# A change to a kernel

A Trainium2 kernel in Tile for eight cores. Each change is traced through the code before it is run; then its result is given, and at the end why.

## The inputs

From the reference program:

~~~python
kernel_name = 'mk_prb_d1_jaxref_r8_c470a9'
~~~

The reference program's inputs, by name, type and shape, before any split over the cores:

~~~text
L0_attn_x: bfloat16 [16, 512, 128]
L0_attn_Wq: bfloat16 [128, 1024]
L0_attn_Wk: bfloat16 [128, 1024]
L0_attn_Wv: bfloat16 [128, 1024]
L0_attn_Wo: bfloat16 [1024, 128]
L0_attn_bo: bfloat16 [128]
L0_attn_rel_pos_bias: bfloat16 [16, 128]
L0_ffn_wqkv: bfloat16 [2, 128, 1536]
L0_ffn_q_scale: bfloat16 [2, 64]
L0_ffn_k_scale: bfloat16 [2, 64]
L0_ffn_wo: bfloat16 [2, 512, 128]
L0_ffn_ln_g: bfloat16 [2, 128]
L0_ffn_ln_b: bfloat16 [2, 128]
L0_ffn_w1: bfloat16 [2, 128, 682]
L0_ffn_b1: bfloat16 [2, 682]
L0_ffn_w2: bfloat16 [2, 341, 128]
L0_ffn_b2: bfloat16 [2, 128]
~~~

## The kernel

This version passes the check below.

~~~python
import numpy as np
import ml_dtypes
from concourse import mybir
import concourse.bass as bass
from concourse.libnrt import PhysicalAddress, get_dma_mask_from_physical, logical_to_physical_core_id
A = mybir.AluOpType
AF = mybir.ActivationFunctionType
BF = mybir.dt.bfloat16
F32 = mybir.dt.float32
NEG = -1e30
RLO, RHI = 1e-30, 1e20
def input_shard_spec():
    return {"L0_attn_x": (("core_a", "core_b", "hbm"), None, None)}
def _consts():
    c = {}
    c["ident"] = np.eye(128)
    c["center"] = np.eye(128) - 1.0 / 128
    c["mean"] = np.full((128, 128), 1.0 / 128)
    r = np.arange(128)[:, None] - 64
    q = np.arange(64)[None, :]
    ok = (r <= q) & (q <= r + 64)
    m = np.where(ok, 0.0, NEG)
    m0 = np.where(ok & (r >= 0), 0.0, NEG)
    c["mask"] = np.concatenate([m0] + [m] * 7, axis=1)
    sel = np.zeros((128, 4, 128))
    for j in range(4):
        for p in range(128):
            for o in range(128):
                if o // 8 == j * 4 + p // 32:
                    sel[p, j, o] = 1.0
    c["sel"] = sel.reshape(128, 512)
    n, dh = 512, 64
    half_idx = np.arange(0, dh, 2, dtype=np.float32)
    inv_freq = (1.0 / 10000.0 ** (half_idx / dh)).astype(np.float32)
    t = np.arange(n, dtype=np.float32)
    fr = t[:, None] * inv_freq[None, :]
    base = (half_idx + 0.4 * dh) / (1.4 * dh)
    power = (t - n // 2) / 32.0
    sc = base[None, :] ** power[:, None]
    cos, sin = np.cos(fr), np.sin(fr)
    for nm, a in (("cq", cos * sc), ("sq", sin * sc), ("ck", cos / sc), ("sk", sin / sc)):
        c[nm] = np.tile(a.T, (4, 1))
    offs, parts, o = {}, [], 0
    for k, v in c.items():
        offs[k] = (o, v.shape[1])
        parts.append(v)
        o += v.shape[1]
    return offs, np.concatenate(parts, axis=1).astype(ml_dtypes.bfloat16)
def _maskq():
    qq = np.arange(64)[:, None]
    r = np.arange(128)[None, :] - 64
    ok = (r <= qq) & (qq <= r + 64)
    m = np.where(ok, 0.0, NEG)
    m0 = np.where(ok & (r >= 0), 0.0, NEG)
    top = np.concatenate([m0, m, m, m], axis=1)
    bot = np.concatenate([m, m, m, m], axis=1)
    return np.concatenate([top, bot], axis=0).astype(ml_dtypes.bfloat16)
def kernel(tc, ins, outs):
    nc = tc.nc
    out = outs[0]
    x = ins["L0_attn_x"]
    offs, cnp = _consts()
    cdram = nc.inline_tensor(cnp, name="kconst")
    mqdram = nc.inline_tensor(_maskq(), name="kmaskq")
    NC = cnp.shape[1]
    SMALL = offs["cq"][0]
    from contextlib import ExitStack
    with ExitStack() as es:
        cp = es.enter_context(tc.sbuf_pool(name="const", bufs=1))
        wp = es.enter_context(tc.sbuf_pool(name="work", bufs=2))
        pA = es.enter_context(tc.psum_pool(name="psA", bufs=4))
        pF = es.enter_context(tc.psum_pool(name="psF", bufs=2))
        cur = [0]
        def atile(shape=(128, 512), dt=F32):
            return pA.tile([*shape], dt, name="a", tag="a")
        def ftile(shape=(128, 512), dt=F32):
            return pF.tile([*shape], dt, name=f"f{cur[0]}", tag=f"f{cur[0]}")
        def nosync(frm, to):
            tc.add_manual_dep(frm, to.name, mybir.DependencyInfo(mybir.DependencyClass.NoSync, mybir.DependencyReason.DATA), reason="table order")
        def act(*a, **k):
            i = nc.scalar.activation(*a, **k)
            ins = getattr(i, "ins", i)
            return ins
        pes = ExitStack()
        pp = pes.enter_context(tc.sbuf_pool(name="pro", bufs=1))
        nc.scalar.preload_act_table_set("natural_log_exp_and_others")
        xt = pp.tile([128, 8, 128], BF, name="xt")
        nc.sync.dma_start(out=xt[:].rearrange("p (b m) c -> p b m c", b=2), in_=x[:, :, :].rearrange("b (p m) c -> p b m c", m=4))
        cs = cp.tile([128, SMALL], BF, name="cs")
        ct = pp.tile([128, NC - SMALL], BF, name="ct")
        nc.scalar.dma_start(out=cs[:, :SMALL], in_=cdram[:, :SMALL])
        def C(k):
            o, n = offs[k]
            return cs[:, o:o + n] if o < SMALL else ct[:, o - SMALL:o - SMALL + n]
        zt = cp.tile([128, 128], BF, name="zt")
        nc.vector.memset(zt[:], 0.0)
        wup = atile()
        for _ in range(9):
            nc.tensor.matmul(wup[:].rearrange("p (k f) -> p k f", k=4), zt[:], zt[:].unsqueeze(1).to_broadcast([128, 4, 128]), start=True, stop=True)
        wraw = []
        wvf = []
        for l in range(2):
            wraw.append(pp.tile([128, 1024], BF, name=f"wraw{l}"))
            wvf.append(cp.tile([128, 512], BF, name=f"wvf{l}"))
        wq = cp.tile([128, 1024], BF, name="wq")
        wk = cp.tile([128, 1024], BF, name="wk")
        wv = cp.tile([128, 1024], BF, name="wv")
        nc.sync.dma_start(out=wraw[0][:], in_=ins["L0_ffn_wqkv"][0, :, 0:1024])
        nc.scalar.dma_start(out=wv[:], in_=ins["L0_attn_Wv"][:, :])
        nc.sync.dma_start(out=wvf[0][:], in_=ins["L0_ffn_wqkv"][0, :, 1024:1536])
        nc.scalar.dma_start(out=wq[:], in_=ins["L0_attn_Wq"][:, :])
        nc.sync.dma_start(out=wk[:], in_=ins["L0_attn_Wk"][:, :])
        nc.sync.dma_start(out=ct[:], in_=cdram[:, SMALL:])
        rows = pp.tile([32, 128], BF, name="rows")
        nc.vector.memset(rows[:], 0.0)
        relb = cp.tile([16, 128], BF, name="relb")
        for ti, nm in enumerate(("L0_ffn_q_scale", "L0_ffn_k_scale")):
            src = ins[nm][:, :].rearrange("l (f d) -> (l f) d", f=2).unsqueeze(1).to_broadcast([4, 4, 32])
            nc.sync.dma_start(out=rows[ti * 4:ti * 4 + 4, :].rearrange("r (h d) -> r h d", h=4), in_=src)
        nc.sync.dma_start(out=rows[8:10, :], in_=ins["L0_ffn_ln_g"][:, :])
        nc.sync.dma_start(out=rows[10:12, :], in_=ins["L0_ffn_ln_b"][:, :])
        nc.sync.dma_start(out=rows[12:14, :], in_=ins["L0_ffn_b2"][:, :])
        b1v = ins["L0_ffn_b1"][:, :].rearrange("l (a j) -> (l a) j", a=2)
        for k, n in enumerate((128, 128, 85)):
            nc.sync.dma_start(out=rows[14 + k * 4:18 + k * 4, 0:n], in_=b1v[:, k * 128:k * 128 + n])
        nc.sync.dma_start(out=relb[:], in_=ins["L0_attn_rel_pos_bias"][:, :])
        nc.sync.dma_start(out=wraw[1][:], in_=ins["L0_ffn_wqkv"][1, :, 0:1024])
        nc.sync.dma_start(out=wvf[1][:], in_=ins["L0_ffn_wqkv"][1, :, 1024:1536])
        w1a = pp.tile([128, 2, 682], BF, name="w1a")
        nc.sync.dma_start(out=w1a[:], in_=ins["L0_ffn_w1"][:, :, :].rearrange("l p c -> p l c"))
        w1s = [w1a[:, 0], w1a[:, 1]]
        wo2, w2s = [], []
        for l in range(2):
            t = cp.tile([128, 4, 128], BF, name=f"wo2{l}")
            nc.sync.dma_start(out=t[:], in_=ins["L0_ffn_wo"][l, :, :].rearrange("(k p) c -> p k c", p=128))
            wo2.append(t)
            t = cp.tile([128, 3, 128], BF, name=f"w2{l}")
            nc.sync.dma_start(out=t[:, 0:2, :], in_=ins["L0_ffn_w2"][l, 0:256, :].rearrange("(k p) c -> p k c", p=128))
            nc.sync.dma_start(out=t[:85, 2, :], in_=ins["L0_ffn_w2"][l, 256:341, :])
            w2s.append(t)
        wo = cp.tile([128, 8, 128], BF, name="wo")
        nc.sync.dma_start(out=wo[:], in_=ins["L0_attn_Wo"][:, :].rearrange("(k p) c -> p k c", p=128))
        bob = cp.tile([128, 2, 128], BF, name="bob")
        nc.sync.dma_start(out=bob[:, 0, :], in_=ins["L0_attn_bo"][:].partition_broadcast(128))
        nc.sync.dma_start(out=bob[:, 1, :], in_=ins["L0_ffn_b2"][1, :].partition_broadcast(128))
        GW = [512, 512]
        gath = [nc.dram_tensor(f"gath{b}", [8, 128, GW[b]], BF) for b in range(2)]
        xcopy = nc.dram_tensor("xcopy", [128, 1024], BF)
        gx = nc.dram_tensor("gx", [8, 128, 1024], BF)
        def zero_gath(b, after):
            flat = gath[b][:, :, :].flatten()
            i = nc.sync.dma_start(out=flat[0:524288].rearrange("(q k f) -> q k f", q=128, f=128), in_=zt[:].unsqueeze(1).to_broadcast([128, 32, 128]))
            nosync(getattr(i, "ins", i), getattr(after, "ins", after))
        ident = C("ident")
        eps5 = cp.tile([128, 1], F32, name="eps5")
        nc.vector.memset(eps5[:], 1e-5)
        eps30 = cp.tile([128, 1], F32, name="eps30")
        nc.vector.memset(eps30[:], 1e-30)
        st = cp.tile([128, 8, 6], F32, name="st")
        mv = cp.tile([128, 8, 2], F32, name="mv")
        lv = cp.tile([128, 8], F32, name="lv")
        rs = cp.tile([128, 8], F32, name="rs")
        xn = pp.tile([128, 8, 128], BF, name="xn")
        xnT = cp.tile([128, 1024], BF, name="xnT")
        hT0 = cp.tile([128, 2, 512], BF, name="hT")
        nc.gpsimd.memset(hT0[64:128, :, 0:1], 0.0)
        def input_norm(b):
            ts = range(b * 4, b * 4 + 4)
            for t in ts:
                nc.vector.bn_stats(out=st[:, t, :], in_=xt[:, t, :])
            for t in ts:
                nc.vector.bn_aggr(out=mv[:, t, :], in_=st[:, t, :])
            act(lv[:, b * 4:b * 4 + 4], mv[:, b * 4:b * 4 + 4, 1], AF.Ln, bias=eps5[:, 0:1])
            act(rs[:, b * 4:b * 4 + 4], lv[:, b * 4:b * 4 + 4], AF.Exp, scale=-0.5)
            for t in ts:
                nc.vector.tensor_scalar(out=xn[:, t, :], in0=xt[:, t, :], scalar1=mv[:, t, 0:1], scalar2=rs[:, t:t + 1],
                                        op0=A.subtract, op1=A.mult)
            xnp = ftile([128, 512], BF)
            for t in ts:
                nc.tensor.transpose(xnp[:, (t - b * 4) * 128:(t - b * 4 + 1) * 128], xn[:, t, :], ident)
            nc.vector.tensor_copy(xnT[:, b * 512:(b + 1) * 512].rearrange("c (p m) -> c p m", m=4), xnp[:].rearrange("c (m p) -> c p m", m=4))
            shift_into(hT0, xnT, b, nc.vector)
        def shift_into(dst, src, b, eng):
            eng.tensor_copy(dst[0:64, b, :], src[0:64, b * 512:(b + 1) * 512])
            eng.tensor_copy(dst[64:128, b, 1:512], src[64:128, b * 512:b * 512 + 511])
        HB = [(0, 128), (128, 128), (256, 85)]
        wqk = []
        tabs = []
        w1p = []
        b1p = []
        for l in range(2):
            wqk.append(cp.tile([128, 2, 2, 2, 128], BF, name=f"wqk{l}"))
            tabs.append(cp.tile([128, 2, 2, 2, 512], BF, name=f"tab{l}"))
        def permute_qk(l):
            for ty in range(2):
                for g in range(2):
                    nc.gpsimd.tensor_copy(
                        wqk[l][:, ty, g].rearrange("p f (h d) -> p f h d", h=4),
                        wraw[l][:, ty * 512 + g * 256:ty * 512 + g * 256 + 256].rearrange("p (h f d) -> p f h d", h=4, f=2))
        def tables(l, eng):
            tt = tabs[l]
            for ty, (cn, sn) in enumerate((("cq", "sq"), ("ck", "sk"))):
                ia, ib = ty * 4 + l * 2, ty * 4 + l * 2 + 1
                for k, nm, v, c in ((0, cn, cv, ia), (0, cn, cv, ib), (1, sn, ncv, ib), (1, sn, cv, ia)):
                    half = 1 if (k == 0) == (c == ib) else 0
                    eng.tensor_scalar(out=tt[:, ty, k, half, :], in0=C(nm), scalar1=v[:, c:c + 1], scalar2=None, op0=A.mult)
        permute_qk(0)
        input_norm(0)
        input_norm(1)
        KP = [cp.tile([128, 2, 2, 576], BF, name=f"KP{b}") for b in range(2)]
        QP = [cp.tile([128, 2, 2, 512], BF, name=f"QP{b}") for b in range(2)]
        VO = [cp.tile([128, 4, 8, 65], BF, name=f"VO{b}") for b in range(2)]
        VE = [cp.tile([128, 4, 8, 65], BF, name=f"VE{b}") for b in range(2)]
        VA = cp.tile([128, 8, 16, 65], BF, name="VA")
        for b in range(2):
            nc.gpsimd.memset(KP[b][:, :, :, 0:64], 0.0)
            nc.gpsimd.memset(VO[b][:, :, :, 64:65], 1.0)
            nc.gpsimd.memset(VE[b][0:64, 0, :, :], 0.0)
        nc.gpsimd.memset(VA[:, :, :, 64:65], 1.0)
        gT2 = cp.tile([128, 3, 2, 512], BF, name="gT")
        rcs = cp.tile([128, 64, 4], F32, name="rcs")
        guard = [False]
        def normalize(o, dst, k):
            rc = rcs[:, k, :].unsqueeze(2)
            nc.vector.reciprocal(rc, o[:, :, 64:65])
            nc.vector.tensor_tensor(out=dst, in0=o[:, :, 0:64], in1=rc.to_broadcast([128, 4, 64]), op=A.mult)
        rnd = {}
        def ffn_qkv(l, b):
            h = hT0[:, b, :]
            XS = {}
            SQS = {}
            for ty in range(2):
                for g in range(2):
                    X = wp.tile([128, 2, 512], BF, name="X", bufs=8)
                    SQ = wp.tile([128, 2, 512], BF, name="SQ", bufs=3)
                    XS[ty, g] = X
                    SQS[ty, g] = SQ
                    for f in range(2):
                        p = ftile()
                        nc.tensor.matmul(p[:], wqk[l][:, ty, g, f, :], h, start=True, stop=True)
                        if f and l == 0 and b == 0:
                            nc.vector.tensor_copy(X[:, f, :], p[:])
                        else:
                            act(X[:, f, :], p[:], AF.Copy)
                    nc.vector.tensor_tensor(out=SQ[:], in0=X[:], in1=X[:], op=A.mult)
                    yield
            pn = ftile()[:]
            i = 0
            for ty in range(2):
                for g in range(2):
                    for f in range(2):
                        nc.tensor.matmul(pn, C("sel")[:, (ty * 2 + g) * 128:(ty * 2 + g + 1) * 128], SQS[ty, g][:, f, :],
                                         start=(i == 0), stop=(i == 7))
                        i += 1
            yield
            act(pn, pn, AF.Ln, bias=eps30[:, 0:1])
            rn = wp.tile([128, 512], BF, name="rn", bufs=2)
            act(rn[:], pn, AF.Exp, scale=-0.5)
            nc.vector.tensor_scalar(out=rn[:], in0=rn[:], scalar1=1e12, scalar2=None, op0=A.min)
            RN = wp.tile([128, 4, 512], BF, name="RN", bufs=1)
            for j in range(4):
                rnd[l, b] = nc.sync.dma_start(out=RN[:, j, :], in_=rn[j * 32:j * 32 + 32:8, :].unsqueeze(1).to_broadcast([4, 32, 512]))
            for m in range(4):
                p = ftile()
                nc.tensor.matmul(p[:], h[:, m * 128:(m + 1) * 128], wvf[l][:], start=True, stop=True)
                act(VO[b][:, m, :, 0:64], p[:].rearrange("p (h d) -> p h d", h=8), AF.Copy)
                yield
            nc.sync.dma_start(out=VE[b][64:128, :], in_=VO[b][0:64, :])
            nc.sync.dma_start(out=VE[b][0:64, 1:4], in_=VO[b][64:128, 0:3])
            for g in range(2):
                for ty in range(2):
                    Xv = XS[ty, g][:]
                    XH = XS[ty, g]
                    eng = nc.gpsimd if g else nc.vector
                    nc.vector.tensor_tensor(out=XH[:], in0=Xv, in1=RN[:, ty * 2 + g:ty * 2 + g + 1, :].to_broadcast([128, 2, 512]), op=A.mult)
                    m1 = wp.tile([128, 2, 512], BF, name="m1", bufs=1)
                    m2 = wp.tile([128, 2, 512], BF, name=f"m2{g}", bufs=1)
                    nc.vector.tensor_tensor(out=m1[:], in0=XH[:], in1=tabs[l][:, ty, 0], op=A.mult)
                    eng.tensor_tensor(out=m2[:], in0=XH[:, ::-1, :], in1=tabs[l][:, ty, 1], op=A.mult)
                    dst = QP[b][:, g] if ty == 0 else KP[b][:, g, :, 64:576]
                    nc.vector.tensor_tensor(out=dst, in0=m1[:], in1=m2[:], op=A.add)
        def ffn_attn(l, b):
            O = wp.tile([128, 4, 512], BF, name="Of", bufs=2)
            Pj = {}
            def sim(g, hp):
                S = [ftile(), ftile()]
                for h in range(2):
                    nc.tensor.matmul(S[h][:], ident, C("mask"), start=True, stop=False)
                for w in range(8):
                    for f in range(2):
                        for hh in range(2):
                            h = hp * 2 + hh
                            nc.tensor.matmul(S[hh][:, w * 64:w * 64 + 64],
                                             KP[b][32 * h:32 * h + 32, g, f, w * 64:w * 64 + 128],
                                             QP[b][32 * h:32 * h + 32, g, f, w * 64:w * 64 + 64],
                                             start=False, stop=(f == 1 and w == 7), tile_position=(32 * h, 0))
                for hh in range(2):
                    P = wp.tile([128, 512], BF, name=f"Pf{b}", bufs=2)
                    act(P[:], S[hh][:], AF.Exp, scale=8.0)
                    Pj[g, hp, hh] = P
            def sim_max(g, hp):
                for hh in range(2):
                    h = hp * 2 + hh
                    S = ftile([128, 4, 128])
                    nc.tensor.matmul(S[:], ident, maskq, start=True, stop=False)
                    for w in range(8):
                        for f in range(2):
                            nc.tensor.matmul(S[(w % 2) * 64:(w % 2) * 64 + 64, w // 2, :],
                                             QP[b][32 * h:32 * h + 32, g, f, w * 64:w * 64 + 64],
                                             KP[b][32 * h:32 * h + 32, g, f, w * 64:w * 64 + 128],
                                             start=False, stop=(f == 1 and w >= 6), tile_position=(32 * h, (w % 2) * 64))
                    mx = wp.tile([128, 4, 1], F32, name="mx", bufs=2)
                    nc.vector.tensor_reduce(out=mx[:, :, 0], in_=S[:], op=A.max, axis=mybir.AxisListType.X)
                    nc.vector.tensor_tensor(out=S[:], in0=S[:], in1=mx[:].to_broadcast([128, 4, 128]), op=A.subtract)
                    E = wp.tile([128, 2, 512], BF, name="SQ", bufs=3)
                    act(E[:, 0, :], S[:].rearrange("p m k -> p (m k)"), AF.Exp, scale=8.0)
                    tp = ftile([128, 512], BF)
                    for m in range(4):
                        nc.tensor.transpose(tp[:, m * 128:(m + 1) * 128], E[:, 0, m * 128:(m + 1) * 128], ident)
                    P = wp.tile([128, 512], BF, name=f"Pf{b}", bufs=2)
                    nc.vector.tensor_copy(P[:], tp[:])
                    Pj[g, hp, hh] = P
            def pv(g, hp):
                for hh in range(2):
                    P = Pj.pop((g, hp, hh))
                    o_ = ftile()
                    nc.tensor.matmul(o_[:], ident, C("mask"), start=True, stop=True)
                    o = o_[:, 0:260].rearrange("p (m d) -> p m d", m=4)
                    hd = g * 4 + hp * 2 + hh
                    for w in range(8):
                        V = VE[b] if w % 2 == 0 else VO[b]
                        nc.tensor.matmul(o[(w % 2) * 64:(w % 2) * 64 + 64, w // 2, :], P[:, w * 64:w * 64 + 64],
                                         V[:, w // 2, hd, :], start=True, stop=True)
                    normalize(o, O[:, :, hd * 64:hd * 64 + 64], 32 + l * 16 + b * 8 + hd)
            js = [(g, hp) for g in range(2) for hp in range(2)]
            for j in js:
                (sim_max if guard[0] else sim)(*j)
                yield
                pv(*j)
                yield
            yield from ffn_o(l, b, O)
        def ffn_o(l, b, O):
            OT = O
            tps = [ftile([128, 2, 512], BF), ftile([128, 2, 512], BF)]
            for k in range(4):
                for m in range(4):
                    nc.tensor.transpose(tps[k // 2][:, k % 2, m * 128:(m + 1) * 128], O[:, m, k * 128:(k + 1) * 128], ident)
            nc.vector.tensor_copy(OT[:, 0:2, :], tps[0][:])
            act(OT[:, 2:4, :], tps[1][:], AF.Copy)
            yield
            y = ftile()[:]
            for k in range(4):
                nc.tensor.matmul(y, wo2[l][:, k, :], OT[:, k, :], start=(k == 0), stop=(k == 3))
            res = xnT if l == 0 else x2T[0]
            nc.vector.tensor_tensor(out=x1[:, b * 512:(b + 1) * 512], in0=y, in1=res[:, b * 512:(b + 1) * 512], op=A.add)
            shift_into(h20, x1, b, nc.vector)
            yield
        h20 = cp.tile([128, 2, 512], BF, name="h2")
        nc.gpsimd.memset(h20[64:128, :, 0:1], 0.0)
        hns = cp.tile([128, 2, 512], BF, name="hns")
        def ffn_ln(l, b):
            hc, va = ftile()[:], ftile()[:]
            nc.tensor.matmul(hc, C("center"), h20[:, b, :], start=True, stop=True)
            sq = wp.tile([128, 512], BF, name="lsq", bufs=1)
            act(sq[:], hc, AF.Square)
            nc.tensor.matmul(va, C("mean"), sq[:], start=True, stop=True)
            act(va, va, AF.Ln, bias=eps5[:, 0:1])
            rstd = wp.tile([128, 512], BF, name="rstd", bufs=1)
            act(rstd[:], va, AF.Exp, scale=-0.5)
            nc.vector.tensor_tensor(out=hns[:, b, :], in0=hc, in1=rstd[:], op=A.mult)
            yield
        def ffn_mlp(l, b):
            gp = None
            for k, (o, n) in enumerate(HB):
                pg = ftile()
                nc.tensor.matmul(pg[:n, :], w1p[l][:, 341 + o:341 + o + n], hns[:, b, :], start=True, stop=True)
                gi = act(gT2[:n, k, b, :], pg[:n, :], AF.Gelu, bias=b1p[l][:n, 3 + k:4 + k])
                if gp is not None:
                    nosync(gi, gp)
                gp = gi
            t = nc.scalar.preload_act_table_set("natural_log_exp_and_others")
            t = getattr(t, "ins", t)
            nosync(t, gi)
            yield
            for k, (o, n) in enumerate(HB):
                pa = ftile()
                nc.tensor.matmul(pa[:n, :], w1p[l][:, o:o + n], hns[:, b, :], start=True, stop=True)
                nc.vector.scalar_tensor_tensor(out=gT2[:n, k, b, :], in0=pa[:n, :], scalar=b1p[l][:n, k:k + 1], in1=gT2[:n, k, b, :],
                                               op0=A.add, op1=A.mult)
            yield
            if l == 0:
                y = ftile()[:]
                for k, (o, n) in enumerate(HB):
                    nc.tensor.matmul(y, w2s[l][:n, k, :], gT2[:n, k, b, :], start=(k == 0), stop=(k == 2))
                nc.vector.scalar_tensor_tensor(out=x2T[0][:, b * 512:(b + 1) * 512], in0=y, scalar=b2f[:, l:l + 1],
                                               in1=x1[:, b * 512:(b + 1) * 512], op0=A.add, op1=A.add)
                shift_into(hT0, x2T[0], b, nc.vector)
                yield
        def attn_v(t):
            for hf in range(2):
                p = atile()
                nc.tensor.matmul(p[:], xnT[:, t * 128:(t + 1) * 128], wv[:, hf * 512:(hf + 1) * 512], start=True, stop=True)
                act(VA[:, t, hf * 8:hf * 8 + 8, 0:64], p[:].rearrange("p (h d) -> p h d", h=8), AF.Copy)
        Ps = {}
        QKs = {}
        def attn_qk(b, pr):
            QK = wp.tile([128, 2, 512], BF, name="QK", bufs=2)
            QKs[b, pr] = QK
            for i, w in enumerate((wq, wk)):
                p = atile()
                nc.tensor.matmul(p[:], w[:, pr * 128:(pr + 1) * 128], xnT[:, b * 512:(b + 1) * 512], start=True, stop=True)
                if i:
                    act(QK[:, i, :], p[:], AF.Copy)
                else:
                    nc.vector.tensor_copy(QK[:, i, :], p[:])
        SEGS = [[(0, 512, 0)], [(1, 384, 0), (3, 128, 384)], [(2, 256, 0)]]
        def attn_s(b, pr, i):
            QK = QKs[b, pr]
            if i == 0:
                Ps[b, pr] = wp.tile([128, 2, 3, 512], BF, name="Pa", bufs=3)
            P = Ps[b, pr]
            S = [atile(), atile()]
            tot = 0
            for kb, n, o in SEGS[i]:
                tot += n
                for h in range(2):
                    nc.tensor.matmul(S[h][:, o:o + n], QK[64 * h:64 * h + 64, 1, kb * 128:(kb + 1) * 128],
                                     QK[64 * h:64 * h + 64, 0, kb * 128:kb * 128 + n], start=True, stop=True)
            for h in range(2):
                act(P[:, h, i, 0:tot], S[h][:, 0:tot], AF.Exp, scale=1.0 / 64)
            eb = EB[:, pr * 2:pr * 2 + 2, ::-1]
            nc.gpsimd.tensor_tensor(out=P[:, :, i, 0:256], in0=P[:, :, i, 0:256], in1=eb, op=A.mult)
            if i == 1:
                nc.gpsimd.tensor_tensor(out=P[:, :, 1, 384:512], in0=P[:, :, 1, 384:512], in1=EB[:, pr * 2:pr * 2 + 2, 255:127:-1], op=A.mult)
        def attn_s_max(b, pr):
            QK = QKs[b, pr]
            P = Ps[b, pr] = wp.tile([128, 2, 3, 512], BF, name="Pa", bufs=3)
            B = wp.tile([128, 2, 512], BF, name="X", bufs=8)
            nc.sync.dma_start(out=B[:], in_=bass.AP(tensor=bscr, offset=pr * 2 * 640, ap=[[1, 128], [640, 2], [1, 512]]))
            for h in range(2):
                for qt in range(4):
                    n = (qt + 1) * 128
                    S = atile()
                    nc.tensor.matmul(S[:, 0:n], QK[64 * h:64 * h + 64, 0, qt * 128:n], QK[64 * h:64 * h + 64, 1, 0:n], start=True, stop=False)
                    nc.tensor.matmul(S[:, 0:n], flip, B[:, h, 512 - n:512], start=False, stop=True)
                    mx = wp.tile([128, 4, 1], F32, name="mx", bufs=2)
                    nc.vector.tensor_reduce(out=mx[:, 0:1, 0], in_=S[:, 0:n], op=A.max, axis=mybir.AxisListType.X)
                    nc.vector.tensor_scalar(out=mx[:, 1, :], in0=mx[:, 0, :], scalar1=-1.0 / 64, scalar2=None, op0=A.mult)
                    E = wp.tile([128, 2, 512], BF, name="SQ", bufs=3)
                    act(E[:, 0, 0:n], S[:, 0:n], AF.Exp, scale=1.0 / 64, bias=mx[:, 1, :])
                    tp = atile([128, 512], BF)
                    for kb in range(qt + 1):
                        nc.tensor.transpose(tp[:, kb * 128:(kb + 1) * 128], E[:, 0, kb * 128:(kb + 1) * 128], ident)
                    for kb in range(qt + 1):
                        dst = P[:, h, kb, (qt - kb) * 128:(qt - kb + 1) * 128] if kb < 3 else P[:, h, 1, 384:512]
                        nc.vector.tensor_copy(dst, tp[:, kb * 128:(kb + 1) * 128])
        OAs = {}
        def attn_pv(b, pr, h):
            P = Ps[b, pr]
            if h == 0:
                OAs[b, pr] = wp.tile([128, 4, 128], BF, name="OA", bufs=2)
            else:
                Ps.pop((b, pr))
            OA = OAs[b, pr]
            o = atile([128, 4, 65])
            hd = pr * 2 + h
            for qt in range(4):
                for kb in range(qt + 1):
                    if kb < 3:
                        lt = P[:, h, kb, (qt - kb) * 128:(qt - kb + 1) * 128]
                    else:
                        lt = P[:, h, 1, 384:512]
                    nc.tensor.matmul(o[:, qt, :], lt, VA[:, b * 4 + kb, hd, :], start=(kb == 0), stop=(kb == qt))
            normalize(o, OA[:, :, h * 64:h * 64 + 64], b * 16 + hd)
        def attn_tp(b, pr):
            OA = OAs.pop((b, pr))
            tp = atile([128, 512], BF)
            for m in range(4):
                nc.tensor.transpose(tp[:, m * 128:(m + 1) * 128], OA[:, m, :], ident)
            nc.vector.tensor_copy(OT0[:, pr, :], tp[:])
        ot = [cp.tile([128, GW[b]], BF, name=f"outt{b}") for b in range(2)]
        def attn_out(b):
            y = atile([128, 4, 128])
            for m in range(4):
                for k in range(8):
                    nc.tensor.matmul(y[:, m, :], OT0[:, k, m::4], wo[:, k, :], start=(k == 0), stop=(k == 7))
            nc.vector.tensor_tensor(out=xb[:, b * 4:b * 4 + 4, :], in0=y[:], in1=xb[:, b * 4:b * 4 + 4, :], op=A.add)
        def final(b):
            y = ftile([128, 4, 128])
            for m in range(4):
                ops = [(gT2[:n, k, b, m::4], w2s[1][:n, k, :]) for k, (o, n) in enumerate(HB)]
                ops += [(x1[:, b * 512 + m:(b + 1) * 512:4], ident)]
                for i, (l_, r_) in enumerate(ops):
                    nc.tensor.matmul(y[:, m, :], l_, r_, start=(i == 0), stop=(i == len(ops) - 1))
            nc.vector.tensor_tensor(out=ot[b][:, 0:512].rearrange("p (m c) -> p m c", m=4), in0=y[:], in1=xb[:, b * 4:b * 4 + 4, :], op=A.add)
        cnt = cp.tile([128, 4], F32, name="cnt")
        cntb = cp.tile([128, 2], BF, name="cntb")
        def in_range(v, lo, hi, acc):
            g = wp.tile([128, 256], BF, name="rng", bufs=1)
            n, p = v.shape[1], v.shape[0]
            nc.vector.tensor_scalar(out=g[0:p, 0:n], in0=v, scalar1=lo, scalar2=None, op0=A.is_ge)
            nc.vector.scalar_tensor_tensor(out=g[0:p, 0:n], in0=v, scalar=hi, in1=g[0:p, 0:n], op0=A.is_le, op1=A.mult)
            nc.vector.tensor_reduce(out=acc, in_=g[0:p, 0:n], op=A.add, axis=mybir.AxisListType.X)
        I32 = mybir.dt.int32
        myfl = cp.tile([1, 1], I32, name="myfl")
        fl = cp.tile([1, 8], I32, name="fl")
        nc.vector.memset(fl[:], 0)
        def check_sums():
            in_range(rcs[:].rearrange("p k m -> p (k m)"), RLO, RHI, cnt[:, 0:1])
            nc.vector.tensor_tensor(out=cntb[:, 0:1], in0=cnt[:, 0:1], in1=cnt[:, 1:2], op=A.add)
            bad = ftile([128, 4])
            nc.tensor.matmul(bad[:, 0:1], C("mean"), cntb[:, 0:1], start=True, stop=True)
            nc.vector.tensor_scalar(out=myfl[:], in0=bad[0:1, 0:1], scalar1=272.0, scalar2=-128.0, op0=A.subtract, op1=A.mult)
        pairs = [(b, pr) for b in range(2) for pr in range(8)]
        outdone = [False, False]
        def attn_units():
            attn_qk(*pairs[0])
            yield
            for t in range(4):
                attn_v(t)
                yield
            for i in range(16 + 2):
                prev = pairs[i - 2] if i >= 2 else None
                if i + 1 < 16:
                    attn_qk(*pairs[i + 1])
                    yield
                if i < 16:
                    attn_s(*pairs[i], 0)
                    yield
                if prev:
                    attn_pv(*prev, 0)
                    yield
                if i < 16:
                    attn_s(*pairs[i], 1)
                    yield
                if prev:
                    attn_pv(*prev, 1)
                    yield
                if i < 16:
                    attn_s(*pairs[i], 2)
                    yield
                if prev:
                    b, pr = prev
                    attn_tp(b, pr)
                    yield
                    if pr == 7:
                        attn_out(b)
                        outdone[b] = True
                        yield
                if 2 <= i < 6:
                    attn_v(4 + i - 2)
                    yield
        def ffn_units(b):
            for l in range(2):
                yield from ffn_qkv(l, b)
                yield from ffn_attn(l, b)
                yield from ffn_ln(l, b)
                yield from ffn_mlp(l, b)
        outv = out[:, :, :].rearrange("(r b) (p m) c -> b r p (m c)", b=2, m=4)
        def gather(cc, b):
            for arm in tc.SwitchCoreId([mybir.EngineType.Pool], n=512):
                node = arm.node_id_4
                phys = [logical_to_physical_core_id(arm.logical - arm.logical % 8 + r, node, trn_type="TRN2") for r in range(8)]
                rank = arm.logical % 8
                to = PhysicalAddress.from_phys(phys[0], node_id=node)
                if b:
                    cc.remote_dma(fl[0:1, rank:rank + 1], myfl[:], remote_sem=cc.sems[2], pid=to.pnc, routing_id=to.rid,
                                  dma_engine_mask=get_dma_mask_from_physical(phys[rank], phys[0]))
                cc.remote_dma(gath[b][rank, :, :], ot[b][:], remote_sem=cc.sems[b], pid=to.pnc, routing_id=to.rid,
                              dma_engine_mask=get_dma_mask_from_physical(phys[rank], phys[0]))
                if b == 0:
                    cc.remote_dma(gx[rank, :, :], xcopy[:, :], remote_sem=cc.sems[b], pid=to.pnc, routing_id=to.rid,
                                  dma_engine_mask=get_dma_mask_from_physical(phys[rank], phys[0]))
                if rank == 0:
                    tot = (2 - b) * sum(bin(get_dma_mask_from_physical(p, phys[0])).count("1") for p in phys)
                    if b:
                        cc.wait_inc(cc.sems[2], tot, acquire=[fl[:]])
                    cc.wait_inc(cc.sems[b], tot, acquire=[gath[b][:, :, :]] + ([] if b else [gx[:, :, :]]))
        def store(b):
            i = nc.sync.dma_start(out=outv[b], in_=gath[b][:, :, 0:512])
            after = rnd[1, 1]
            nosync(getattr(i, "ins", i), getattr(after, "ins", after))
        au, f0, f1 = attn_units(), ffn_units(0), ffn_units(1)
        def steps(g, n=1):
            cur[0] = 1 if g is f1 else 0
            for _ in range(n):
                if next(g, "end") == "end":
                    return False
            return True
        steps(f0, 4)
        cvp = atile([128, 32], BF)
        nc.tensor.transpose(cvp[:], rows[:], ident[0:32, 0:32])
        cv = cp.tile([128, 32], F32, name="cv")
        nc.vector.tensor_copy(cv[:], cvp[:])
        ncv = cp.tile([128, 8], F32, name="ncv")
        nc.vector.tensor_scalar(out=ncv[:], in0=cv[:, 0:8], scalar1=-1.0, scalar2=None, op0=A.mult)
        lnbb = cp.tile([128, 2], BF, name="lnbb")
        nc.vector.tensor_copy(lnbb[:], cv[:, 10:12])
        lngf = cv[:, 8:10]
        b2f = cv[:, 12:14]
        tables(0, nc.vector)
        permute_qk(1)
        tables(1, nc.gpsimd)
        for l in range(2):
            bp = atile([128, 6])
            nc.vector.memset(bp[:], 0.0)
            for ag in range(2):
                for k, (o, n) in enumerate(HB):
                    nc.tensor.matmul(bp[:n, ag * 3 + k:ag * 3 + k + 1], w1s[l][:, ag * 341 + o:ag * 341 + o + n],
                                     lnbb[:, l:l + 1], start=True, stop=True)
            bb = cp.tile([128, 6], F32, name=f"b1p{l}")
            nc.vector.tensor_tensor(out=bb[:].rearrange("p (a k) -> p a k", a=2), in0=bp[:].rearrange("p (a k) -> p a k", a=2), in1=cv[:, 14:26].rearrange("p (k l a) -> p l a k", k=3, l=2)[:, l], op=A.add)
            b1p.append(bb)
            t = cp.tile([128, 682], BF, name=f"w1p{l}")
            nc.vector.tensor_scalar(out=t[:], in0=w1s[l], scalar1=lngf[:, l:l + 1], scalar2=None, op0=A.mult)
            w1p.append(t)
        xb = cp.tile([128, 8, 128], F32, name="xb")
        nc.gpsimd.tensor_tensor(out=bob[:, 0, :], in0=bob[:, 0, :], in1=bob[:, 1, :], op=A.add)
        nc.gpsimd.tensor_tensor(out=xb[:], in0=xt[:], in1=bob[:, 0:1, :].to_broadcast([128, 8, 128]), op=A.add)
        nb0 = cp.tile([16, 1], F32, name="nb0")
        nc.vector.tensor_scalar(out=nb0[:], in0=relb[:, 0:1], scalar1=-1.0 / 64, scalar2=None, op0=A.mult)
        erow = cp.tile([16, 384], BF, name="erow")
        nc.vector.memset(erow[:, 0:128], 1.0)
        nc.vector.memset(erow[:, 256:384], 0.0)
        act(erow[:, 128:256], relb[:], AF.Exp, scale=1.0 / 64, bias=nb0[:, 0:1])
        erow_d = erow[:, 128:256]
        escr = nc.dram_tensor("escr", [16, 384], BF)
        nc.sync.dma_start(out=escr[:, :], in_=erow[:])
        EB = cp.tile([128, 16, 256], BF, name="EB")
        hank = bass.AP(tensor=escr, offset=0, ap=[[1, 128], [384, 16], [1, 256]])
        nc.sync.dma_start(out=EB[:], in_=hank)
        pes.close()
        cp2 = es.enter_context(tc.sbuf_pool(name="const2", bufs=1, reuse_waits="tile"))
        x1 = cp2.tile([128, 1024], BF, name="x1T")
        x1T = [x1, x1]
        x2T = [cp2.tile([128, 1024], BF, name="x2T")]
        OT0 = cp2.tile([128, 8, 512], BF, name="OTA")
        OTA = [OT0, OT0]
        nc.vector.memset(cnt[:], 0.0)
        in_range(erow_d, 1e-8, 1e8, cnt[0:16, 1:2])
        order = [f0] * 5
        order += [f0, f1] * 60
        nf, na = 125, 120
        fi, ai = 4, 0
        alive = {0: True, 1: True}
        for g in order + [f0, f1] * 20:
            which = 0 if g is f0 else 1
            if alive[which]:
                alive[which] = steps(g)
                fi += alive[which]
            while ai * nf < (fi - 10) * na and steps(au):
                ai += 1
        while not outdone[0]:
            steps(au)
        zero_gath(0, rnd[0, 1])
        zero_gath(1, rnd[0, 1])
        i = nc.sync.dma_start(out=xcopy[:, :], in_=x[:, :, :].flatten().rearrange("(p f) -> p f", p=128))
        nosync(getattr(i, "ins", i), rnd[0, 1].ins)
        cur[0] = 0
        final(0)
        with tc.collective(replica_groups=[list(range(8))], shared_outs=[g_[:, :, :] for g_ in gath + [gx]] + [fl[:]], sems=3) as cc:
            cc.wait_entry_barrier(synchronizes=[g_[:, :, :] for g_ in gath + [gx]] + [fl[:]])
            gather(cc, 0)
            store(0)
            while steps(au):
                pass
            cur[0] = 1
            check_sums()
            final(1)
            gather(cc, 1)
            store(1)
        fi32 = cp2.tile([1, 2], I32, name="fi32")
        nc.vector.tensor_reduce(out=fi32[:, 0:1], in_=fl[:], op=A.max, axis=mybir.AxisListType.X)
        nc.vector.tensor_scalar(out=fi32[:, 1:2], in0=fi32[:, 0:1], scalar1=1.0, scalar2=None, op0=A.min)
        redo = nc.values_load(fi32[0:1, 1:2], min_val=0, max_val=1, skip_runtime_bounds_check_because="the value is a count clamped to 1")
        gxb = gx[:, :, :].rearrange("r p f -> (r p f)").rearrange("(b p m c) -> b p m c", b=16, p=128, m=4)
        outb = out[:, :, :].rearrange("b (p m) c -> b p m c", m=4)
        with tc.If(redo > 0, preferred_fallthrough_block=False):
            guard[0] = True
            cur[0] = 0
            maskq = EB[:, 0:2, :].rearrange("p a b -> p (a b)")
            nc.sync.dma_start(out=maskq, in_=mqdram[:, :])
            flip = EB[:, 2, 0:128]
            nc.vector.tensor_copy(flip, ident[:, ::-1])
            brow = wp.tile([128, 2, 512], BF, name="m1", bufs=1)[:].rearrange("p a b -> p (a b)")
            nc.vector.memset(brow[0:16, 512:640], NEG)
            nc.vector.tensor_copy(brow[0:16, 0:384], relb[:, 0:1].to_broadcast([16, 384]))
            nc.vector.tensor_copy(brow[0:16, 384:512], relb[:])
            bscr = nc.dram_tensor("bscr", [16, 640], BF)
            nc.sync.dma_start(out=bscr[:, :], in_=brow[0:16, 0:640])
            with tc.For_i(0, 16, 1) as bi:
                xf_ = wp.tile([128, 2, 512], BF, name="X", bufs=8)
                xf = xf_[:, 0, :].rearrange("p (m c) -> p m c", m=4)
                nf_ = wp.tile([128, 2, 512], BF, name="X", bufs=8)
                nf = nf_[:, 0, :].rearrange("p (m c) -> p m c", m=4)
                nc.sync.dma_start(out=xf, in_=gxb[bass.ds(bi, 1)].rearrange("o p m c -> (o p) m c"))
                nc.gpsimd.tensor_tensor(out=xb[:, 0:4, :], in0=xf, in1=bob[:, 0:1, :].to_broadcast([128, 4, 128]), op=A.add)
                for t in range(4):
                    nc.vector.bn_stats(out=st[:, t, :], in_=xf[:, t, :])
                    nc.vector.bn_aggr(out=mv[:, t, :], in_=st[:, t, :])
                act(lv[:, 0:4], mv[:, 0:4, 1], AF.Ln, bias=eps5[:, 0:1])
                act(rs[:, 0:4], lv[:, 0:4], AF.Exp, scale=-0.5)
                xp = atile([128, 512], BF)
                for t in range(4):
                    nc.vector.tensor_scalar(out=nf[:, t, :], in0=xf[:, t, :], scalar1=mv[:, t, 0:1], scalar2=rs[:, t:t + 1],
                                            op0=A.subtract, op1=A.mult)
                    nc.tensor.transpose(xp[:, t * 128:(t + 1) * 128], nf[:, t, :], ident)
                nc.vector.tensor_copy(xnT[:, 0:512].rearrange("c (p m) -> c p m", m=4), xp[:].rearrange("c (m p) -> c p m", m=4))
                shift_into(hT0, xnT, 0, nc.vector)
                for _ in ffn_units(0):
                    pass
                for t in range(4):
                    attn_v(t)
                for pr in range(8):
                    attn_qk(0, pr)
                    attn_s_max(0, pr)
                    attn_pv(0, pr, 0)
                    attn_pv(0, pr, 1)
                    attn_tp(0, pr)
                attn_out(0)
                final(0)
                nc.sync.dma_start(out=outb[bass.ds(bi, 1)].rearrange("o p m c -> (o p) m c"), in_=ot[0][:].rearrange("p (m c) -> p m c", m=4))
~~~

## The check

Each version is built for the chip and then run in the instruction-level simulator with its race detector on. The run must end, and the outputs must be finite and agree with the reference within bounds. A version can fail by a data race, a semaphore race, a deadlock, NaN or inf, wrong values, a read of memory that it has not written, or a refusal by the build. The simulator fills memory that was never written with NaN and refuses most reads of bytes that still belong to an earlier tile. Tile gives a tile its slot at its first write; tiles of one tag take their slots in the order in which the code first writes them, while other ready work may be reordered; a deadlock over slots is found when the kernel is built.

## Change 1, to the kernel above

~~~diff
--- before.py
+++ after.py
@@ -14,6 +14,7 @@
 def _consts():
     c = {}
     c["ident"] = np.eye(128)
+    c["flip"] = np.eye(128)[::-1]
     c["center"] = np.eye(128) - 1.0 / 128
     c["mean"] = np.full((128, 128), 1.0 / 128)
     r = np.arange(128)[:, None] - 64
@@ -417,7 +418,7 @@
         def attn_s(b, pr, i):
             QK = QKs[b, pr]
             if i == 0:
-                Ps[b, pr] = wp.tile([128, 2, 3, 512], BF, name="Pa", bufs=3)
+                Ps[b, pr] = wp.tile([128, 2, 3, 512], BF, name="Pa", bufs=2)
             P = Ps[b, pr]
             S = [atile(), atile()]
             tot = 0
@@ -426,15 +427,14 @@
                 for h in range(2):
                     nc.tensor.matmul(S[h][:, o:o + n], QK[64 * h:64 * h + 64, 1, kb * 128:(kb + 1) * 128],
                                      QK[64 * h:64 * h + 64, 0, kb * 128:kb * 128 + n], start=True, stop=True)
+                for h in range(2):
+                    nb = min(n, 256)
+                    nc.tensor.matmul(S[h][:, o:o + nb], C("flip"), EB[:, pr * 2 + h, 0:nb], start=False, stop=True)
             for h in range(2):
                 act(P[:, h, i, 0:tot], S[h][:, 0:tot], AF.Exp, scale=1.0 / 64)
-            eb = EB[:, pr * 2:pr * 2 + 2, ::-1]
-            nc.gpsimd.tensor_tensor(out=P[:, :, i, 0:256], in0=P[:, :, i, 0:256], in1=eb, op=A.mult)
-            if i == 1:
-                nc.gpsimd.tensor_tensor(out=P[:, :, 1, 384:512], in0=P[:, :, 1, 384:512], in1=EB[:, pr * 2:pr * 2 + 2, 255:127:-1], op=A.mult)
         def attn_s_max(b, pr):
             QK = QKs[b, pr]
-            P = Ps[b, pr] = wp.tile([128, 2, 3, 512], BF, name="Pa", bufs=3)
+            P = Ps[b, pr] = wp.tile([128, 2, 3, 512], BF, name="Pa", bufs=2)
             B = wp.tile([128, 2, 512], BF, name="X", bufs=8)
             nc.sync.dma_start(out=B[:], in_=bass.AP(tensor=bscr, offset=pr * 2 * 640, ap=[[1, 128], [640, 2], [1, 512]]))
             for h in range(2):
@@ -442,7 +442,7 @@
                     n = (qt + 1) * 128
                     S = atile()
                     nc.tensor.matmul(S[:, 0:n], QK[64 * h:64 * h + 64, 0, qt * 128:n], QK[64 * h:64 * h + 64, 1, 0:n], start=True, stop=False)
-                    nc.tensor.matmul(S[:, 0:n], flip, B[:, h, 512 - n:512], start=False, stop=True)
+                    nc.tensor.matmul(S[:, 0:n], C("flip"), B[:, h, 512 - n:512], start=False, stop=True)
                     mx = wp.tile([128, 4, 1], F32, name="mx", bufs=2)
                     nc.vector.tensor_reduce(out=mx[:, 0:1, 0], in_=S[:, 0:n], op=A.max, axis=mybir.AxisListType.X)
                     nc.vector.tensor_scalar(out=mx[:, 1, :], in0=mx[:, 0, :], scalar1=-1.0 / 64, scalar2=None, op0=A.mult)
@@ -618,12 +618,12 @@
         nc.gpsimd.tensor_tensor(out=bob[:, 0, :], in0=bob[:, 0, :], in1=bob[:, 1, :], op=A.add)
         nc.gpsimd.tensor_tensor(out=xb[:], in0=xt[:], in1=bob[:, 0:1, :].to_broadcast([128, 8, 128]), op=A.add)
         nb0 = cp.tile([16, 1], F32, name="nb0")
-        nc.vector.tensor_scalar(out=nb0[:], in0=relb[:, 0:1], scalar1=-1.0 / 64, scalar2=None, op0=A.mult)
+        nc.vector.tensor_scalar(out=nb0[:], in0=relb[:, 0:1], scalar1=-1.0, scalar2=None, op0=A.mult)
         erow = cp.tile([16, 384], BF, name="erow")
-        nc.vector.memset(erow[:, 0:128], 1.0)
-        nc.vector.memset(erow[:, 256:384], 0.0)
-        act(erow[:, 128:256], relb[:], AF.Exp, scale=1.0 / 64, bias=nb0[:, 0:1])
-        erow_d = erow[:, 128:256]
+        nc.vector.memset(erow[:, 0:127], NEG)
+        nc.vector.memset(erow[:, 255:384], 0.0)
+        nc.vector.tensor_scalar(out=erow[:, 127:255], in0=relb[:, ::-1], scalar1=nb0[:, 0:1], scalar2=None, op0=A.add)
+        erow_d = erow[:, 127:255]
         escr = nc.dram_tensor("escr", [16, 384], BF)
         nc.sync.dma_start(out=escr[:, :], in_=erow[:])
         EB = cp.tile([128, 16, 256], BF, name="EB")
@@ -637,7 +637,7 @@
         OT0 = cp2.tile([128, 8, 512], BF, name="OTA")
         OTA = [OT0, OT0]
         nc.vector.memset(cnt[:], 0.0)
-        in_range(erow_d, 1e-8, 1e8, cnt[0:16, 1:2])
+        in_range(erow_d, -64.0, 64.0, cnt[0:16, 1:2])
         order = [f0] * 5
         order += [f0, f1] * 60
         nf, na = 125, 120
@@ -680,8 +680,6 @@
             cur[0] = 0
             maskq = EB[:, 0:2, :].rearrange("p a b -> p (a b)")
             nc.sync.dma_start(out=maskq, in_=mqdram[:, :])
-            flip = EB[:, 2, 0:128]
-            nc.vector.tensor_copy(flip, ident[:, ::-1])
             brow = wp.tile([128, 2, 512], BF, name="m1", bufs=1)[:].rearrange("p a b -> p (a b)")
             nc.vector.memset(brow[0:16, 512:640], NEG)
             nc.vector.tensor_copy(brow[0:16, 0:384], relb[:, 0:1].to_broadcast([16, 384]))
~~~

### Trace

1. Hunks in order.
 - `_consts` gains `c["flip"]`, a 128-column constant between `ident` and `center`. Every later offset, `SMALL` and the width of `cs` move by 128.
 - `attn_s`: tag `Pa` goes from `bufs=3` to `bufs=2`.
 - `attn_s`: two extra matmuls per segment add `C("flip")` times `EB` into the `S` PSUM tiles. The two gpsimd multiplies on `P` are removed.
 - `attn_s_max`: `bufs=2` for `Pa`, and `C("flip")` replaces the local `flip`.
 - `erow` holds additive logits instead of exponentials, `nb0` loses its 1/64, and `erow_d` moves to columns 127:255.
 - `in_range(erow_d, ...)` gets the bounds -64 and 64.
 - In the `If` block the `flip` slice of `EB` and its copy are removed.

2. Constants. The columns before `cq` become ident 128, flip 128, center 128, mean 128, mask 512, sel 512, so `SMALL` = 1536. `flip` sits at offset 128, below `SMALL`, so `C("flip")` reads `cs[:, 128:256]`. The line `nc.scalar.dma_start(out=cs[:, :SMALL], in_=cdram[:, :SMALL])` writes it. `ct` keeps its width, since `NC` and `SMALL` grow together. Space: `cs` grows by 256 bytes per partition, while one `Pa` buffer less gives back 2*3*512*2 = 6144 bytes. Space falls.

3. Is the new bias indexed correctly? `hank` gives EB[p,h,j] = erow[h, p+j]. The matmul with lhsT `flip` gives out[m,n] = EB[127-m,h,n] = erow[h,127+n-m]. With key m and query n, distance d = n-m:
 - d = 0 reads erow[127], which is relb[:,127] minus relb[:,0].
 - d = 127 reads erow[254], which is relb[:,0] minus itself, 0.
 - d < 0 reads the `NEG` columns 0:127.
 - d > 127 reads the zeros from 255 on; the largest index is 127+255 = 382, inside 384.

 The old code read erow[m+255-n], which at d = 0 was column 255, the exponential of relb[:,127], and at d = 127 column 128, relb[:,0]. The same table results. The 1/64 scale now comes from the Exp, which matches `nb0` losing its 1/64. Writes 0:127, 127:255 and 255:384 cover all 384 columns.

4. Does accumulation with `start=False` after a matmul already marked `stop=True` add? By the Trainium skill's PSUM page, last_mm changes nothing, and a matmul without first_mm adds where the bit is set. In segment list 1, (1,384,0) runs its QK matmul and its flip matmul on columns 0:256 first. Then (3,128,384) starts with first_mm, which clears the bits of the whole bank but not its data, and its own flip matmul follows on 384:512, where the bits have just been set. No partial sum is still awaiting an addition. The widths `nb` are 256, 256, 128, 256, matching the old multiplies. `NEG` is finite, so products with the zeros of `flip` are zero, and Exp of about -1.6e28 is 0.

5. Who writes `EB` before the new PE read? The `EB` DMA is written in code before the first `steps(au)`, so the dependency is tracked. Both operands are bf16 in SBUF, legal for TensorE. In the guard block, `ident[:, ::-1]` and `np.eye(128)[::-1]` are the same matrix; no remaining line uses the local name `flip`. The count check still sums 128 ones over each of 16 rows if the differences lie in the bounds.

6. Now `Pa` with two slots. Question: can the pipeline in `attn_units` live with two? It runs `attn_s(*pairs[i], ...)` interleaved with `attn_pv` of `pairs[i - 2]`. Iteration i = 0 first-writes Pa tile 0 (slot 0), and i = 1 first-writes tile 1 (slot 1). At these trips `prev` is None, so neither is read yet.

7. Iteration i = 2, prev = pairs[0]. In code order:
 - `attn_qk(*pairs[3])`: two a-tiles, drained by a ScalarE copy and a VectorE copy into `QK`. The `QK` buffer it needs belonged to pair 1, whose score matmuls precede; these drain.
 - `attn_s(*pairs[2], 0)`: `S = [atile(), atile()]`, call them A0 and A1. Their matmuls need no `Pa`. Their reader is `act(P[:, h, i, 0:tot], S[h]...)`, the first write of Pa tile 2. Both slots hold tiles 0 and 1, so that write needs tile 0 released.
 - Tile 0's last readers are the matmuls of `attn_pv(*pairs[0], 1)`, with `lt = P[:, h, kb, ...]` at h = 1.
 - `attn_pv(*pairs[0], 0)`: `o = atile([128, 4, 65])`, call it B0. It reads tile 0, `normalize` drains it, and B0 is free again.
 - `attn_s(*pairs[2], 1)`: A2 and A3. Their readers are also Exp writes into Pa tile 2.
 - `attn_pv(*pairs[0], 1)`: `o = atile(...)`, call it B1.

8. Count the `a` slots: `pA` has `bufs=4`. A0, A1, A2, A3 occupy all four, B0 having returned its slot. B1 is written after A3 in code, and tiles of one tag take their slots in that order, so B1 cannot go ahead of A2 and A3. B1 needs one of A0 to A3 released. Each of those needs an Exp into Pa tile 2. Tile 2 needs tile 0 released. Tile 0 needs the matmuls into B1. The cycle closes: B1 → A0 → Pa tile 2 → Pa tile 0 → B1.

9. Is there an escape? A different ready-work order does not help, since the Exp of both heads targets the same tile 2 and the order of first writes in tag `a` is fixed. The FFN units use `f0`/`f1` tags from `psF`, so they give no `a` slot back. `attn_v(4)` comes later still in the iteration. With three `Pa` slots, tile 2 took a free slot and A0, A1 drained at once, and at i = 3 tile 3 needed tile 0, already finished in iteration 2; so three was the exact depth of this two-iteration lag. The removed gpsimd multiplies do not bear on it.

10. Remaining place: the guard block runs `attn_pv` for both heads directly after `attn_s_max` writes its tile, so two slots suffice there.

11. Weighing: the arithmetic of the additive bias, the constant and the space all hold. The two-deep `Pa` against four `a` PSUM slots forms a cycle at i = 2 on every schedule, so the forecast is a deadlock, expected to be found when the kernel is built, before any value is computed.

Verdict before the run: it deadlocks (chance of passing: 4 in 100).

### Result

The version deadlocked.

~~~text
concourse.bass_interp.DeadlockException: Deadlock detected!
Tile Pa_861 (needed by I-868, InstActivation from kernel.py::82) is waiting for a slot of tag 'Pa' (without tag= or offset=, a tile's tag is its name) of pool 'work' (bufs=2); all of that tag's slots are held by Pa_634, Pa_755.
Tile a_927 (needed by I-928, InstMatmult from kernel.py::473) is waiting for a slot of tag 'a' (without tag= or offset=, a tile's tag is its name) of pool 'psA' (bufs=4); all of that tag's slots are held by a_862, a_863, a_907, a_908.
If the tiles on a line above must be live at the same time, raise bufs= for their tag or give some of them another tag.
Core 0, ins I-929, InstMatmult from kernel.py::473 deadlocked waiting for instruction I-928, InstMatmult from kernel.py::473 to start in instruction I-929
Core 0, ins I-930, InstMatmult from kernel.py::473 deadlocked waiting for instruction I-929, InstMatmult from kernel.py::473 to start in instruction I-930
Core 0, ins I-933, InstMatmult from kernel.py::473 deadlocked waiting for instruction I-932, InstMatmult from kernels/tile_own_5
~~~

## Trying a fix

Steps 6 to 9 found it: `Pa_861` is tile 2, `Pa_634` and `Pa_755` tiles 0 and 1; `a_862`, `a_863`, `a_907`, `a_908` are A0 to A3, and `a_927` is B1. Both `attn_pv` calls must precede `attn_s(*pairs[i], 0)`; this keeps two `Pa` buffers.

~~~diff
--- before.py
+++ after.py
@@ -525,15 +525,15 @@
                     attn_qk(*pairs[i + 1])
                     yield
+                if prev:
+                    attn_pv(*prev, 0)
+                    yield
+                if prev:
+                    attn_pv(*prev, 1)
+                    yield
                 if i < 16:
                     attn_s(*pairs[i], 0)
                     yield
-                if prev:
-                    attn_pv(*prev, 0)
-                    yield
                 if i < 16:
                     attn_s(*pairs[i], 1)
-                    yield
-                if prev:
-                    attn_pv(*prev, 1)
                     yield
                 if i < 16:
~~~

Every reader of the `Pa` tile two iterations back now comes before the new tile's first write, and its `a` tiles take their slots before the new score tiles, so the cycle is gone. `QK` and `OA` keep their two-deep lag, the yields keep their number, and no space is added. The remaining risk is the additive bias, which has not run to its end yet: its `start=False` sums and its values. Chance of passing: 87 in 100.

The patched version stopped with an error in the simulator.

~~~text
concourse.bass_interp.WorkerFailure: Worker process crashed during simulation: 1 (exit code 1), 2 (exit code 1), 3 (exit code 1), 4 (exit code 1), 5 (exit code 1), 6 (exit code 1), 7 (exit code 1), 8 (exit code 1)
Worker 1 raised RuntimeError: I-639: start=False matmul into a_635 outside an open accumulation group in that PSUM bank (none started, already stopped, or the data belongs to another group): missing start=True?
(The other workers' errors are in this exception's `raised`, and on stderr.)
~~~

### A second try, on top of the first

The deadlock is gone, and a fault that it hid now shows. The message names I-639, a `start=False` matmul into `a_635`, and offers three reasons, "none started, already stopped" or another group's data. In `attn_s` the score matmul into `S[h]` carries `start=True, stop=True`, so it opens and closes the group; the added `C("flip")` matmul with `start=False` then finds it stopped. Step 4 judged this by the chip, where the stop flag changes nothing, but the check refuses it. One repair is to leave the group open until the bias is added: `stop=False` on the score matmul, while the flip matmul keeps `stop=True`. In segment list 1 the first pair stops before the second starts. `attn_s_max` already has this form, and `sim` also closes a bank by a matmul on only some of its columns.

~~~diff
--- before.py
+++ after.py
@@ -427,5 +427,5 @@
                 for h in range(2):
                     nc.tensor.matmul(S[h][:, o:o + n], QK[64 * h:64 * h + 64, 1, kb * 128:(kb + 1) * 128],
-                                     QK[64 * h:64 * h + 64, 0, kb * 128:kb * 128 + n], start=True, stop=True)
+                                     QK[64 * h:64 * h + 64, 0, kb * 128:kb * 128 + n], start=True, stop=False)
                 for h in range(2):
                     nb = min(n, 256)
~~~

Each flip matmul now falls in the group that its score matmul opened in the same bank, and its `stop=True` closes the group before the Exp reads. Columns 256:512 of segment 0 get no bias and are closed with the bank, as in `sim`. The risks are that the simulator wants a stop on every column, and that the second start in segment list 1 is queued ahead of the first flip; `attn_pv` restarts groups in one bank likewise and passes. Chance of passing: 84 in 100.

The patched version passed the check.

The pass confirms both repairs together: the reordered `attn_pv` calls cure the deadlock. The `stop=False` edit only quiets the simulator's group rule: the flag has no effect on the chip, where the patched version was not run. Given up is the interleaving of score and `attn_pv` units; the two-iteration lag stays. The first try's "must precede `attn_s(*pairs[i], 0)`" is too strong: with both before `attn_s(*pairs[i], 1)`, only A0 and A1 would be held. Its "two-deep lag" of `QK` and `OA` is a count of buffers: a `QK` tile is read one iteration after it is written, and an `OA` tile in the same iteration.

## Why change 1 failed

The rule that a tile takes its slot at its first write, and tiles of one tag in code order, is stated with the check. Before the change the third `Pa` slot protected these lines: the first write of pair i's tile found a slot free although pair i - 2 had not been read to its end, so the score tiles of tag `a` drained.

The second fault has its own rule, printed by the simulator: in this kernel a `start=False` matmul must fall in an open accumulation group of its PSUM bank. The chip does not refuse an addition after a stop, since by the Trainium skill's PSUM page the last_mm flag changes nothing. Before the change each score matmul in `attn_s` was a group of its own, with nothing added afterwards.

On a chip. The build stops while the instructions are being ordered, so no program exists and nothing reaches a chip.

The trace in hindsight. The forecast was right, and by the real cause; steps 7 and 8 decided it. Recounted: 1536 columns of `SMALL`, 6144 bytes per `Pa` buffer, `nb` of 256, 256, 128, 256, and the largest `erow` index 382.

Step 4 answered its opening question for the chip only. The first try's run shows that the simulator refuses a `start=False` matmul after one marked `stop=True`, so step 11 was too quick to leave the deadlock as the only fault: mending the slots alone did not pass. The patched version keeps the additive bias and the two-slot `Pa`, and its pass supports steps 3 and 5 and step 4's point about the cleared bits. It also shows that step 10's two slots build. No step rested on left-out lines.

To carry over. When a change lowers `bufs` of a tile that a software pipeline reads some iterations later, compare the new count with the lag plus one. If it is short, the new tile's first write must wait for the old tile's last reader. Check whether that reader can run without anything that itself waits for the blocked write; here it needed a PSUM slot of a tag that the blocked writer's tiles already filled. Reads placed in code before that write, as in the patch, let the smaller count suffice. When a matmul with `start=False` is added, check too that it falls in an open accumulation group of its PSUM bank: in this kernel the simulator asks for it even where the chip does not.
